# A change to a kernel

A Trainium2 kernel in raw Bass. Each change is traced through the code before it is run; then its result is given, and at the end why.

## The inputs

The reference program's inputs, by name, type and shape:

~~~text
x: float32 [6250, 256]
src: int32 [106250]
dst: int32 [106250]
edge_type_11: int32 [106250]
L0_gnn_weight: float32 [256, 256]
L0_gnn_bias: float32 [256]
L0_gnn_alpha: float32 [11, 1]
L0_mix_Wqkv: float32 [256, 768]
L0_mix_Wout: float32 [256, 256]
L0_mix_gamma: float32 [256]
L0_ffn_sW1: float32 [256, 256]
L0_ffn_sb1: float32 [256]
L0_ffn_sW2: float32 [256, 128]
L0_ffn_sb2: float32 [128]
L0_ffn_sW3: float32 [128, 256]
L0_ffn_sb3: float32 [256]
L0_ffn_eW1: float32 [4, 256, 128]
L0_ffn_eb1: float32 [4, 128]
L0_ffn_eW2: float32 [4, 128, 64]
L0_ffn_eb2: float32 [4, 64]
L0_ffn_eW3: float32 [4, 64, 256]
L0_ffn_eb3: float32 [4, 256]
L0_ffn_gW: float32 [256, 4]
L0_ffn_gb: float32 [4]
~~~

## The kernel

This version passes the check below. Parts that the changes do not touch are left out, as marked.

~~~python
from contextlib import ExitStack
import concourse.bass as bass
from concourse import mybir
F32 = mybir.dt.float32
I32 = mybir.dt.int32
ALU = mybir.AluOpType
ACT = mybir.ActivationFunctionType
AX = mybir.AxisListType
P = 128
EPS = 1e-5
HEADS = 8
COL_SHIFT, ROW_SHIFT, ID_BITS, REL_MASK = 4, 17, 13, 15
ID_MASK = (1 << ID_BITS) - 1
BIAS = 1 << 30
PAD_ROW = 8000
class Tally:
    def __init__(self, eng, sem):
        self.eng, self.sem, self.count, self.marks = eng, sem, 0, 0
    def mark(self, ins):
        ins.then_inc(self.sem, 1)
        self.count = self.count + 1
        self.marks += 1
    def settle(self):
        self.eng.wait_ge(self.sem, self.count)
class FinalUnits:
    def __init__(self, nc, eng, half_rows, unit_rows, units):
        self.nc, self.eng, self.half_rows = nc, eng, half_rows
        self.unit_rows, self.units = unit_rows, units
        self.begun = eng.alloc_register(f"units_begun_{eng.engine.name}")
        eng.reg_mov(self.begun, 0)
    def next(self):
        return self.eng.snap(self.begun, min_val=0, max_val=self.units - 1)
    def left(self):
        return self.eng.If(self.eng.snap(self.begun, min_val=0, max_val=self.units) < self.units)
    def run_left(self, unit):
        steps = 5
        with self.eng.Fori(0, self.units // steps):
            with self.left():
                with self.eng.Fori(0, steps):
                    with self.left():
                        unit(self.next())
    def begin(self):
        self.eng.reg_add(self.begun, self.begun, 1)
    def due(self, i):
        _, rows = self.nc.values_load_multi_w_load_instructions(
            self.half_rows[0:1, bass.ds(i * 2 - 1, 1)], engines=[self.eng.engine], min_val=0,
            max_val=self.unit_rows * self.units - 1,
            skip_runtime_bounds_check_because="clamped to the last node when unpacked, and rows are not negative")
        n = self.eng.snap(self.begun, min_val=0, max_val=self.units)
        return self.eng.If(n * self.unit_rows + (self.unit_rows - 1) < rows[0])
def either(eng, tallies, case, one, other):
    at = [(t.count, t.marks) for t in tallies]
    with eng.If(case):
        one()
    ends = [t.marks for t in tallies]
    for t, (count, marks) in zip(tallies, at):
        t.count, t.marks = count, marks
    with eng.Else():
        other()
    assert ends == [t.marks for t in tallies]
def repeat(eng, tally, body, first, end):
    start = tally.count
    body(first, False)
    per = tally.count - start
    with eng.Fori(first + 1, end) as i:
        if per:
            tally.count = i * per + (start - first * per)
        body(i, True)
    tally.count = start + per * (end - first)
def program(nc, x, src, dst, edge_type, gnn_w, gnn_b, alpha, wqkv, wout, gamma,
            sw1, sb1, sw2, sb2, sw3, sb3, ew1, eb1, ew2, eb2, ew3, eb3, gw, gb, out):
    N, D = x.shape
    E = src.shape[0]
    R = alpha.shape[0]
    K2 = D // P
    U = 125
    UNITS = N // U
    PAIRS = UNITS // 2
    DH = D // HEADS
    SCALE = float(DH) ** -0.5
    NE, EH1, EH2 = ew1.shape[0], ew1.shape[2], ew2.shape[2]
    assert N % (2 * U) == 0 and D == 256 and E % U == 0 and N < PAD_ROW < 1 << ID_BITS
    ECOLS = E // U
    NCOLS = N // U
    MSGS = 2 * E + N
    BITS = (MSGS - 1).bit_length()
    COLS = (1 << BITS) // P
    BLOCKS = COLS // P
    TILES = -(-MSGS // P)
    RING = 16
    HALF = RING // 2
    WINDOW = 64
    PAIR_ACC = 2
    BODIES = -(-TILES // RING)
    HALF_ACC = RING + 1
    BODY_ACC = 2 * HALF_ACC
    TILE_END = BODIES * RING + 1
    WIDE = -(-(N + P) // D) * D
    CHUNK = 10
    CHUNKS = UNITS // CHUNK
    GROUP = CHUNK // 2
    assert UNITS % CHUNK == 0 and UNITS * D <= K2 * WIDE and 4 * PAIRS < BODIES
    GT0 = D + U
    with ExitStack() as ctx:
        def sb(name, shape, dt=F32):
            return ctx.enter_context(nc.sbuf_tensor(name, shape, dt))
        def sem(name):
            return ctx.enter_context(nc.semaphore(name))
        ctx.enter_context(nc.allow_non_contiguous_dma(reason="bias columns of a few hundred elements"))
        xn_dram = nc.dram_tensor("xn_dram", (N, D), F32).ap()
        xnt_dram = nc.dram_tensor("xnt_dram", (P, UNITS, K2 * U), F32).ap()
        xb_dram = nc.dram_tensor("xb_dram", (N, D), F32).ap()
        base_dram = nc.dram_tensor("base_dram", (N, D), F32).ap()
        bank = [ctx.enter_context(nc.psum_tensor(f"bank{i}", [P, 512], F32)) for i in range(8)]
        wqkv_s = sb("wqkv_s", [P, K2, 3 * D])
# ... lines 116 to 123 left out
        gw_s = sb("gw_s", [P, K2, NE])
# ... lines 125 to 131 left out
        gb_b = sb("gb_b", [P, NE])
# ... lines 133 to 139 left out
        before = sb("before", [P, NE, NE])
# ... lines 141 to 148 left out
        xnt = sb("xnt", [P, 2, K2, U])
        t0 = sb("t0", [P, 2, D])
# ... lines 151 to 165 left out
        t3t = sb("t3t", [P, 2, K2, U])
# ... lines 167 to 221 left out
        q_q, q_sub, q_exp, q_norm, q_tr, q_trc, q_o, q_var, q_rstd, q_ln, q_base = (sem(n) for n in (
            "q_q", "q_shifted", "q_exp", "q_softmax", "q_transposed", "q_t", "q_mix", "q_var", "q_rstd",
            "q_layernorm", "q_base"))
# ... lines 225 to 250 left out
        NW = 20
# ... lines 252 to 285 left out
            def rows_of(u):
                return u * U if isinstance(u, int) else sp.snap(u * U)
            t = Tally(sp, s_order["sp"])
            def p1(c, warm):
                at = c * CHUNK if not warm else sp.snap(c * CHUNK)
                at5 = c * CHUNK + GROUP if not warm else sp.snap(c * CHUNK + GROUP)
                for g, a in ((0, at), (1, at5)):
                    sp.wait_ge(n_trc, c * CHUNK + GROUP * (g + 1))
                    sp.dma_start(xnt_dram[:, bass.ds(a, GROUP), :],
                                 xnt_ring[:, GROUP * g:GROUP * g + GROUP].rearrange("p m k n -> p m (k n)")
                                 ).then_inc(n_tstore[g], 16)
                sp.wait_ge(n_xn, c * CHUNK + CHUNK)
                sp.dma_start(xn_dram.rearrange("(u p) d -> p u d", p=U)[:, bass.ds(at, CHUNK), :],
                             x_all[0:U, bass.ds(at, CHUNK), :]).then_inc(n_store, 16)
            repeat(sp, t, p1, 0, CHUNKS)
            def xb(b, warm):
                at = [rows_of(2 * b + s) for s in range(2)]
                for s in range(2):
                    if warm:
                        sp.wait_ge(b_sum, 2 * b + s - 1)
                    sp.dma_start(xin[0:U, s], x[bass.ds(at[s], U), :]).then_inc(b_ld[s], 16)
                for s in range(2):
                    sp.wait_ge(b_sum, 2 * b + s + 1)
                    sp.dma_start(xb_dram[bass.ds(at[s], U), :], t2[0:U, s]).then_inc(b_st[s], 16)
# ... lines 310 to 313 left out
            def load_xnt(b, freed, count):
                at = 2 * b if isinstance(b, int) else sp.snap(2 * b)
                if count is not None:
                    sp.wait_ge(freed, count)
                sp.dma_start(xnt[:].rearrange("p s k n -> p s (k n)"),
                             xnt_dram[:, bass.ds(at, 2), :]).then_inc(s_tl, 16)
            def p2(b, warm):
                load_xnt(b, c_kv, 2 * b if warm else None)
            repeat(sp, t, p2, 0, PAIRS)
            load_xnt(0, c_kv, UNITS)
            def p3(b, warm):
                at = [rows_of(2 * b + s) for s in range(2)]
                if not isinstance(b, int) or b < PAIRS - 1:
                    load_xnt(b + 1, q_q, 2 * b + 2)
                for s in range(2):
                    if warm:
                        sp.wait_ge(q_base, 2 * b)
                    sp.dma_start(xin[0:U, s], xb_dram[bass.ds(at[s], U), :]).then_inc(s_xl[s], 16)
                for s in range(2):
                    sp.wait_ge(q_base, 2 * b + s + 1)
                    sp.dma_start(base_dram[bass.ds(at[s], U), :], t2[0:U, s]).then_inc(s_stored[s], 16)
# ... lines 335 to 340 left out
            def load_base(n):
                at = sp.snap(n * U)
                sp.wait_ge(q_base, n + UNITS)
                sp.dma_start(xin[0:U, 0], base_dram[bass.ds(at, U), :]).then_inc(s_xl[0], 16)
                final.begin()
# ... lines 346 to 352 left out
        def _(pool):
            t = Tally(pool, s_pl)
            t.mark(pool.memset(ident[:], 0.0))
            t.mark(pool.memset(ones[:], 1.0))
            t.mark(pool.memset(half_pow[:], -0.5))
            pool.memset(zeros[:], 0.0).then_inc(s_const, 1)
            t.mark(pool.memset(g5[:], 1.0))
            t.mark(pool.memset(before[:], 1.0))
            t.settle()
            pool.affine_select(out=ident[:], in_=ident[:], compare_op=ALU.not_equal, fill=1.0, base=0,
# ... lines 363 to 374 left out
            def xb(b, warm):
                for s in range(2):
                    if warm:
                        pool.wait_ge(b_st[s], 16 * b)
                    pool.wait_ge(b_ld[s], 16 * b + 16)
                    pool.tensor_tensor(t2[0:U, s], xin[0:U, s], gnnb_b[0:U], ALU.add).then_inc(b_sum, 1)
            repeat(pool, t, xb, 0, PAIRS)
            pool.wait_ge(n_store, 16 * CHUNKS)
# ... lines 383 to 387 left out
            def gathers(i, warm):
                for j in range(RING):
                    if j % HALF == 0:
                        t.settle()
                        pool.wait_ge(g_idx, 2 * i + j // HALF + 1)
                        t.mark(pool.tensor_tensor(carrier[0:1], half_pow[0:1], half_pow[0:1], ALU.add))
                    pool.indirect_dma_start(gath[:, j], None, xn_dram[:, :],
                                            bass.IndirectOffsetOnAxis(ap=cols[:, j:j + 1], axis=0)).then_inc(g_in[j], 16)
            repeat(pool, t, gathers, 0, BODIES)
        @block.scalar
        def _(act):
# ... lines 399 to 401 left out
            def p1(c, warm):
                for m in range(CHUNK + 1):
                    u = c * CHUNK + m
                    if m < CHUNK:
                        act.wait_ge(n_xn, u + 1)
                        if warm or m >= 2:
                            act.wait_ge(n_tr, u - 1)
                        act.copy(t0[0:U, m % 2], x_all[0:U, bass.ds(u, 1), :].rearrange("p a d -> p (a d)")
                                 ).then_inc(n_cp, 1)
                    if m >= 1:
# ... lines 412 to 429 left out
            def p2(b, warm):
                for s in range(2):
                    u = 2 * b + s
                    act.wait_ge(c_kv, u + 1)
                    if warm:
                        act.wait_ge(c_ctx, u - 1)
                    act.activation(t0[0:U, s], bank[4 + s][0:U, 0:D], ACT.Exp).then_inc(c_exp, 1)
                    act.copy(t1[0:U, s], bank[4 + s][0:U, D:2 * D]).then_inc(c_v, 1)
            repeat(act, t, p2, 0, PAIRS)
            def p3(b, warm):
                for s in range(2):
                    u = 2 * b + s
                    act.wait_ge(q_sub, u + 1)
                    if warm:
                        act.wait_ge(q_tr, u - 1)
                    for h in range(HEADS):
                        last = act.activation(t0[0:U, s, h * DH:(h + 1) * DH], bank[4 + s][0:U, h * DH:(h + 1) * DH],
                                              ACT.Exp, bias=head[0:U, s, 2, h:h + 1])
                    last.then_inc(q_exp, 1)
                for s in range(2):
                    u = 2 * b + s
                    act.wait_ge(q_tr, u + 1)
                    if warm:
                        act.wait_ge(q_o, u - 1)
                    act.copy(h1t[:, s], bank[4 + s][:, 0:K2 * U].rearrange("p (k n) -> p k n", k=K2)).then_inc(q_trc, 1)
            repeat(act, t, p3, 0, PAIRS)
            final = FinalUnits(nc, act, half_row, U, UNITS)
            def weights_out(n):
                act.wait_ge(f_gt, n)
                act.copy(g5t[:, 0], bank[5][0:NE + 1, GT0:GT0 + U]).then_inc(f_gtc, 1)
            def result_out(n):
                at = n * U - U if isinstance(n, int) else act.snap(nc.s_assert_within(n * U - U, 0, N - U))
                act.wait_ge(f_res, n)
                act.dma_start(out[bass.ds(at, U), :], t2[0:U, 0]).then_inc(s_stored[0], 16)
            def gate_part(n):
                act.wait_ge(f_zn, n)
                act.copy(t1[0:U, 1], t1[0:U, 0]).then_inc(f_keep, 1)
                act.wait_ge(f_2, n)
                act.activation(h2t[:, 0], bank[5][:, D:D + U], ACT.Relu, bias=sb2_s[:, 0:1]).then_inc(f_h2, 1)
                act.wait_ge(f_gl, n)
                act.activation(gs[0:U, 0, 1], gs[0:U, 0, 0], ACT.Exp).then_inc(f_ge, 1)
                act.wait_ge(f_p, n)
                act.activation(gs[0:U, 0, 4], gs[0:U, 0, 3], ACT.Exp).then_inc(f_pe, 1)
                weights_out(n)
            def unit(acc, n):
                act.wait_ge(g_acc, acc)
                act.copy(xnt[:, 0], agg[:, :, bass.ds(n * U, U)]).then_inc(f_ag, 1)
                with act.If(n > 0):
                    gate_part(n)
                act.wait_ge(f_tr, n + 1)
                act.copy(t3t[:, 0], bank[4][:, D:D + K2 * U].rearrange("p (k n) -> p k n", k=K2)).then_inc(f_znt, 1)
                act.wait_ge(f_h, n + 1)
                for k in range(K2):
# ... lines 483 to 491 left out
            with act.Fori(2 * PAIRS, BODIES) as i:
                with final.due(i):
                    n = final.next()
                    unit(BODY_ACC * i - HALF_ACC, n)
            final.run_left(lambda n: unit(BODY_ACC * BODIES, n))
            gate_part(UNITS)
            result_out(UNITS)
        @block.vector
        def _(dve):
            t = Tally(dve, s_v)
            def do(ins):
                t.mark(ins)
                t.settle()
            V = nc.vector
            dve.wait_ge(s_const, 7)
            dve.wait_ge(s_w, 16 * (NW + 1))
            for b in range(7):
                t.mark(V.tensor_scalar(bit_i[:, b:b + 1], iota_p[:], b, 1, ALU.logical_shift_right, ALU.bitwise_and))
            t.mark(V.memset(kmax[:], -3.0e38))
            t.mark(V.tensor_scalar(spread[:].rearrange("e q p -> e (q p)"),
                                   expert_i[:].rearrange("e q h g -> e (q h g)"), 0.0, None, ALU.is_equal))
            t.settle()
            do(V.tensor_scalar(sign[:], bit_i[:], -2.0, 1.0, ALU.mult, ALU.add))
            V.memset(ctx_t[:], 0.0).then_inc(s_constv, 1)
            dve.wait_ge(s_e, 48)
            A, B = sort_a, sort_b
            Ai, Bi = A[:].bitcast(I32), B[:].bitcast(I32)
            pad = BIAS | PAD_ROW << ROW_SHIFT | R
            t.mark(V.memset(Ai, pad))
            do(V.tensor_scalar(typ_s[0:U], typ_s[0:U], BIAS, None, ALU.bitwise_or))
            for row, col, c0 in ((src_s, dst_s, 0), (dst_s, src_s, ECOLS)):
                do(V.tensor_scalar(mid_s[0:U], col[0:U], COL_SHIFT, None, ALU.logical_shift_left))
                do(V.tensor_tensor(mid_s[0:U], mid_s[0:U], typ_s[0:U], ALU.bitwise_or))
                do(V.tensor_scalar(Ai[0:U, c0:c0 + ECOLS], row[0:U], ROW_SHIFT, None, ALU.logical_shift_left))
                do(V.tensor_tensor(Ai[0:U, c0:c0 + ECOLS], Ai[0:U, c0:c0 + ECOLS], mid_s[0:U], ALU.bitwise_or))
            own = Ai[0:U, 2 * ECOLS:2 * ECOLS + NCOLS]
            do(V.tensor_scalar(own, node_s[0:U], ROW_SHIFT, BIAS | R, ALU.logical_shift_left, ALU.bitwise_or))
            do(V.tensor_scalar(node_s[0:U], node_s[0:U], COL_SHIFT, None, ALU.logical_shift_left))
            do(V.tensor_tensor(own, own, node_s[0:U], ALU.bitwise_or))
            do(V.tensor_scalar(A[:], A[:], sign[:, 0:1], None, ALU.mult))
            buf = [A, B]
            at = 0
            nready = 0
            def compare(j, k, negated=False, ready=False):
                nonlocal at, nready
                todo = []
                def pick(y, x0, x1, op):
                    todo.append((y, x0, x1, op))
                a, o = buf[at], buf[1 - at]
                i = 1 << j
                if k is None:
                    va, vo = (z[:].rearrange("p (o t i) -> p o t i", t=2, i=i) for z in (a, o))
                    pick(vo[:, :, 0], va[:, :, 0], va[:, :, 1], ALU.min)
                    pick(vo[:, :, 1], va[:, :, 0], va[:, :, 1], ALU.max)
                else:
                    m = 1 << (k - j - 1)
                    va, vo = (z[:].rearrange("p (o d m t i) -> p o d m t i", d=2, m=m, t=2, i=i) for z in (a, o))
# ... lines 549 to 567 left out
            def turn():
                nonlocal at, nturn
                signs = turns[nturn][1]
                for q in range(2, 4):
                    dve.wait_ge(s_turn, 4 * nturn + q + 1)
                    for lo, hi, sc in signs[q]:
                        t.mark(V.tensor_scalar(buf[1 - at][:, lo:hi], bank[q][:, lo - 512 * q:hi - 512 * q], sc, None,
                                               ALU.mult))
                t.settle()
                nturn += 1
                dve.wait_ge(s_eva, 2 * nturn)
                at = 1 - at
# ... lines 580 to 596 left out
            do(V.scalar_tensor_tensor(var, var, 1.0 / D, dif, ALU.mult, ALU.add))
            V.tensor_scalar(var, var, EPS, None, ALU.add).then_inc(n_var, 1)
            dve.wait_ge(n_rstd, 1)
            KLAG = 4
            def p1(c, warm):
                for m in range(CHUNK + KLAG):
                    u = c * CHUNK + m
                    if m < CHUNK:
                        xu = x_all[0:U, bass.ds(u, 1)].rearrange("p a d -> p (a d)")
                        V.tensor_scalar(xu, xu, mean_all[0:U, bass.ds(u, 1)], rstd_all[0:U, bass.ds(u, 1)],
                                        ALU.subtract, ALU.mult).then_inc(n_xn, 1)
                    if m >= KLAG:
                        dve.wait_ge(n_kt, u - KLAG + 1)
                        dve.wait_ge(n_kmax, u - KLAG)
                        V.tensor_tensor(kmax[:], bank[3 + (m - KLAG) % 5][:, 0:K2 * U].rearrange("p (k n) -> p k n", k=K2),
                                        kmax[:], ALU.max).then_inc(n_kmax, 1)
            repeat(dve, t, p1, 0, CHUNKS)
            dve.wait_ge(n_kmax, UNITS)
            do(V.tensor_reduce(nkmax[:], kmax[:], AX.X, ALU.max))
            V.tensor_scalar(nkmax[:], nkmax[:], -1.0, None, ALU.mult).then_inc(m_neg, 1)
            for k in range(8, BITS + 1):
                turn()
# ... lines 619 to 625 left out
            S, T = buf[at], buf[1 - at]
# ... lines 627 to 634 left out
            do(V.tensor_tensor(pairs[:, :, 0], pairs[:, :, 0], pairs[:, :, 1], ALU.max))
            do(V.tensor_scalar(wide[:], pairs[:, :, 0], float(WINDOW), None, ALU.is_ge))
            dve.wait_ge(n_zero, 1)
            for s in range(2):
                dve.wait_ge(n_tstore[s], 16 * CHUNKS)
            tmp = gath_flat[:, 0:COLS]
            for r in range(R):
                if r == 0:
                    do(V.tensor_scalar(wgt[:], Ti, 0.0, alpha_b[:, 0:1], ALU.is_equal, ALU.mult))
                else:
                    do(V.tensor_scalar(tmp, Ti, float(r), alpha_b[:, r:r + 1], ALU.is_equal, ALU.mult))
                    do(V.tensor_tensor(wgt[:], wgt[:], tmp, ALU.add))
            def unpack_cols(tile0, j0):
                V.tensor_scalar(cols[:, j0:j0 + HALF], Si[:, bass.ds(tile0, HALF)], COL_SHIFT, ID_MASK,
                                ALU.logical_shift_right, ALU.bitwise_and).then_inc(g_idx, 1)
            unpack_cols(0, 0)
            unpack_cols(HALF, HALF)
            def rows_from(table, at, count):
                _, vals = nc.values_load_multi_w_load_instructions(
                    table[0:1, bass.ds(at, count)], engines=[dve.engine], min_val=0, max_val=N - 1,
                    skip_runtime_bounds_check_because="clamped to the last node when unpacked, and rows are not negative")
                return vals
            def one_hot(i, j, r0, width):
                tile = RING * i + j
                V.tensor_scalar(hot[:, j, 0:width], nodes[:, bass.ds(r0, width)], row_f[:, bass.ds(tile, 1)],
                                wgt[:, bass.ds(tile, 1)], ALU.is_equal, ALU.mult).then_inc(g_hot, 1)
            def add_window(b, r0, width):
                window = agg[:, :, bass.ds(r0, width)]
                return V.tensor_tensor(window, bank[b][:, 0:K2 * width].rearrange("p (k n) -> p k n", k=K2), window,
                                       ALU.add)
            def accumulate_half(i, half, r0):
                dve.wait_ge(g_mm, RING * i + HALF * (half + 1))
                if half or not isinstance(i, int) or i > 0:
                    dve.wait_ge(g_acc, BODY_ACC * i + HALF_ACC * half)
                add_window(half, r0, WINDOW).then_inc(g_acc, HALF_ACC)
            def narrow_body(i, started, beside):
                rows = rows_from(half_row, 2 * i - 1 if started else 2 * i, 3 if started else 2)
                for j in range(RING):
                    if j == PAIR_ACC and started:
                        accumulate_half(i - 1, 1, rows[0])
                        unpack_cols(RING * i + HALF, HALF)
                    if j == HALF + PAIR_ACC:
                        accumulate_half(i, 0, rows[-2])
                        unpack_cols(RING * i + RING, 0)
                    one_hot(i, j, rows[-1] if j >= HALF else rows[-2], WINDOW)
                    if j in beside:
                        beside[j]()
            def wide_body(i, started, beside):
                if started:
                    accumulate_half(i - 1, 1, rows_from(half_row, 2 * i - 1, 1)[0])
                    unpack_cols(RING * i + HALF, HALF)
                for q in range(0, RING, 4):
                    rows = rows_from(first, RING * i + q, 4)
                    for j in range(q, q + 4):
                        one_hot(i, j, rows[j - q], P)
                        dve.wait_ge(g_mm, RING * i + j + 1)
                        if j or started:
                            dve.wait_ge(g_acc, BODY_ACC * i + j)
                        add_window(j % 2, rows[j - q], P).then_inc(g_acc, 1)
                        if j == HALF - 1:
                            unpack_cols(RING * i + RING, 0)
                dve.wait_ge(g_acc, BODY_ACC * i + RING)
                V.memset(bank[1][:, 0:K2 * WINDOW], 0.0).then_inc(g_acc, 1)
                for j in sorted(beside):
                    beside[j]()
            def is_narrow(i):
                _, vals = nc.values_load_multi_w_load_instructions(
                    wide[0:1, bass.ds(i, 1)], engines=[dve.engine], min_val=0, max_val=1,
                    skip_runtime_bounds_check_because="made by a comparison")
                return vals[0] < 1
            def gather_body(i, started, beside, tallies):
                either(dve, tallies, is_narrow(i), lambda: narrow_body(i, started, beside),
                       lambda: wide_body(i, started, beside))
            repeat(dve, t, lambda i, warm: gather_body(i, warm, {}, [t]), 0, PAIRS)
            dve.wait_ge(c_end, K2)
            for h in range(HEADS):
                k, p0 = h // 4, DH * (h % 4)
                t.mark(V.tensor_copy(ctx_t[p0:p0 + DH, k, p0:p0 + DH], bank[6 + k][p0:p0 + DH, h * DH:(h + 1) * DH]))
            for k in range(K2):
                t.mark(V.reciprocal(ksum_r[:, k:k + 1], bank[6 + k][:, D:D + 1]))
            t.settle()
            V.tensor_scalar(ksum_r[:], ksum_r[:], SCALE, None, ALU.mult).then_inc(w_ctx, 1)
            dve.wait_ge(w_ctx, 1)
            dve.wait_ge(w_mm, 1)
            for k in range(K2):
                V.tensor_scalar(mix_w[:, k], bank[4][:, k * D:k * D + D], ksum_r[:, k:k + 1], None,
                                ALU.mult).then_inc(w_done, 1)
            def moments(t, units):
                def do(ins):
                    t.mark(ins)
                    t.settle()
                for q, unit in enumerate(units):
                    t.mark(V.bn_stats(stats[0:U, q], unit))
                t.settle()
                w = len(units)
                st = stats[0:U, 0:w]
                mean, var, dif = mv[0:U, 0:w, 0], mv[0:U, 0:w, 1], mdif[0:U, 0:w]
                t.mark(V.tensor_tensor(mean, st[:, :, 1], st[:, :, 4], ALU.add))
                t.mark(V.tensor_tensor(dif, st[:, :, 1], st[:, :, 4], ALU.subtract))
                do(V.tensor_tensor(var, st[:, :, 2], st[:, :, 5], ALU.add))
                t.mark(V.tensor_scalar(mean, mean, 0.5, None, ALU.mult))
                do(V.scalar_tensor_tensor(dif, dif, 0.25, dif, ALU.mult, ALU.mult))
                do(V.scalar_tensor_tensor(var, var, 1.0 / D, dif, ALU.mult, ALU.add))
                do(V.tensor_scalar(var, var, EPS, None, ALU.add))
                y, a = rstd[0:U, 0:w, 0], newton[0:U, 0:w]
                do(V.tensor_scalar(y.bitcast(I32), var.bitcast(I32), 1, None, ALU.logical_shift_right))
                do(V.tensor_scalar(y.bitcast(I32), y.bitcast(I32), -1.0, float(0x5F3759DF), ALU.mult, ALU.add))
                for _ in range(3):
                    do(V.tensor_tensor(a, y, y, ALU.mult))
                    do(V.scalar_tensor_tensor(a, a, -0.5, var, ALU.mult, ALU.mult))
                    do(V.scalar_tensor_tensor(y, a, 1.5, y, ALU.add, ALU.mult))
            def mix_norm(b):
                for s in range(2):
                    dve.wait_ge(q_o, 2 * b + s + 1)
                moments(t, [bank[6][0:U, 0:D], bank[7][0:U, 0:D]])
                for s in range(2):
                    V.scalar_tensor_tensor(t1[0:U, s], bank[6 + s][0:U, 0:D], mv[0:U, s, 0:1], gamma_b[0:U],
                                           ALU.subtract, ALU.mult).then_inc(q_ln, 1)
                dve.wait_ge(q_ln, 2 * b + 2)
                for s in range(2):
                    dve.wait_ge(s_xl[s], 16 * b + 16)
                    dve.wait_ge(s_stored[s], 16 * b)
                    V.scalar_tensor_tensor(t2[0:U, s], t1[0:U, s], rstd[0:U, s], xin[0:U, s], ALU.mult,
                                           ALU.add).then_inc(q_base, 1)
            def p3_steps(b, warm):
                def heads_max():
                    for s in range(2):
                        q = bank[4 + s][0:U, 0:D].rearrange("p (h d) -> p h d", h=HEADS)
                        dve.wait_ge(q_q, 2 * b + s + 1)
                        t.mark(V.tensor_reduce(head[0:U, s, 0], q, AX.X, ALU.max))
                    t.settle()
                    for s in range(2):
                        V.tensor_scalar(head[0:U, s, 2], head[0:U, s, 0], -1.0, None, ALU.mult).then_inc(q_sub, 1)
                def heads_scale():
                    for s in range(2):
                        e = t0[0:U, s].rearrange("p (h d) -> p h d", h=HEADS)
                        dve.wait_ge(q_exp, 2 * b + s + 1)
                        do(V.tensor_reduce(head[0:U, s, 0], e, AX.X, ALU.add))
                        do(V.reciprocal(head[0:U, s, 1], head[0:U, s, 0]))
                        V.tensor_tensor(e, e, head[0:U, s, 1].unsqueeze(2).to_broadcast([U, HEADS, DH]),
                                        ALU.mult).then_inc(q_norm, 1)
                steps = {9: heads_max, 15: heads_scale}
                if warm:
                    steps[12] = lambda: mix_norm(b - 1)
                return steps
            gather_body(PAIRS, True, p3_steps(0, False), [t])
            repeat(dve, t, lambda i, warm: gather_body(i, True, p3_steps(i - PAIRS, True), [t]), PAIRS + 1, 2 * PAIRS)
            mix_norm(PAIRS - 1)
            final = FinalUnits(nc, dve, half_row, U, UNITS)
            f = Tally(dve, f_order)
            V.memset(carrier[64:65], 0.0).then_inc(f_keep, 1)
            HEAD_STEPS, GATE_STEPS = 19, 12
            fg = Tally(dve, f_gate_order)
            V.memset(carrier[96:97], 0.0).then_inc(f_gate_order, GATE_STEPS)
            def experts(n):
                dve.wait_ge(f_2, n)
                for q in range(NE // 2):
                    last = V.tensor_scalar(e2t[:, 0, q], bank[7][:, q * U:q * U + U], eb2_s[:, q:q + 1], 0.0,
                                           ALU.add, ALU.max)
                last.then_inc(f_e2, 1)
                dve.wait_ge(f_e2, n)
                dve.wait_ge(f_gb, n)
                V.tensor_tensor(e2g[:, 0], e2t[:, 0], bank[3][:, 0:2 * U].rearrange("p (q n) -> p q n", q=2),
                                ALU.mult).then_inc(f_e2g, 1)
            def result(n):
                dve.wait_ge(f_o, n)
                dve.wait_ge(f_keep, n + 1)
                dve.wait_ge(s_stored[0], n * 16 + (16 * PAIRS - 16))
                V.tensor_tensor(t2[0:U, 0], bank[2][0:U, D:2 * D], t1[0:U, 1], ALU.add).then_inc(f_res, 1)
            def residual(n):
                assert f.marks % HEAD_STEPS == 0
                f.count = n * HEAD_STEPS
                dve.wait_ge(f_keep, n + 1)
                dve.wait_ge(f_y, n + 1)
                dve.wait_ge(s_xl[0], n * 16 + (16 * PAIRS + 16))
                V.tensor_tensor(t1[0:U, 0], bank[4][0:U, 0:D], xin[0:U, 0], ALU.add).then_inc(q_base, 1)
                dve.wait_ge(q_base, n + (UNITS + 1))
                moments(f, [t1[0:U, 0]])
                V.tensor_scalar(t0[0:U, 0], t1[0:U, 0], mv[0:U, 0, 0:1], rstd[0:U, 0], ALU.subtract,
                                ALU.mult).then_inc(f_zn, 1)
            def gates(n):
                def do(ins):
                    fg.mark(ins)
                    fg.settle()
                assert fg.marks % GATE_STEPS == 0
                fg.count = n * GATE_STEPS
                g = gs[0:U, 0]
                h = head[0:U, 0, 0]
                dve.wait_ge(f_log, n)
                do(V.tensor_tensor(g[:, 0], bank[2][0:U, 0:NE], gb_b[0:U], ALU.add))
                do(V.tensor_reduce(h[:, 0:1], g[:, 0], AX.X, ALU.max))
                V.tensor_scalar(g[:, 0], g[:, 0], h[:, 0:1], None, ALU.subtract).then_inc(f_gl, 1)
                dve.wait_ge(f_ge, n)
                do(V.tensor_reduce(h[:, 0:1], g[:, 1], AX.X, ALU.add))
                do(V.reciprocal(h[:, 1:2], h[:, 0:1]))
                V.tensor_scalar(g[:, 3], g[:, 1], h[:, 1:2], None, ALU.mult).then_inc(f_p, 1)
                dve.wait_ge(f_p, n)
                mine = g[:, 3].unsqueeze(2).to_broadcast([U, NE, NE])
                other = g[:, 3].unsqueeze(1).to_broadcast([U, NE, NE])
                sq = gsq[0:U, 0]
                fg.mark(V.tensor_tensor(sq[:, 0], other, mine, ALU.is_gt))
                do(V.tensor_tensor(sq[:, 1], other, mine, ALU.is_equal))
                do(V.tensor_tensor(sq[:, 1], sq[:, 1], before[0:U], ALU.mult))
                do(V.tensor_tensor(sq[:, 2], sq[:, 1], sq[:, 0], ALU.add))
                do(V.tensor_reduce(g[:, 5], sq[:, 2], AX.X, ALU.add))
                dve.wait_ge(f_pe, n)
                do(V.scalar_tensor_tensor(g[:, 6], g[:, 5], 1.5, g[:, 4], ALU.is_lt, ALU.mult))
                do(V.tensor_reduce(h[:, 2:3], g[:, 6], AX.X, ALU.add))
                do(V.reciprocal(h[:, 3:4], h[:, 2:3]))
                V.tensor_scalar(g5[0:U, 0, 0:NE], g[:, 6], h[:, 3:4], None, ALU.mult).then_inc(f_g, 1)
            def after_first(n, step):
                def run():
                    with dve.If(n > 0):
                        step(n)
                return run
            def unit_steps(n):
                return {4: after_first(n, gates), 9: lambda: residual(n), 12: after_first(n, experts),
                        15: after_first(n, result)}
            with dve.Fori(2 * PAIRS, BODIES) as i:
                with final.due(i):
                    n = final.next()
                    gather_body(i, True, unit_steps(n), [f, fg])
                    final.begin()
                with dve.Else():
                    gather_body(i, True, {}, [])
            accumulate_half(BODIES - 1, 1, rows_from(half_row, 2 * BODIES - 1, 1)[0])
            def rest(n):
                steps = unit_steps(n)
                for j in sorted(steps):
                    steps[j]()
                final.begin()
            final.run_left(rest)
            gates(UNITS)
            experts(UNITS)
            result(UNITS)
        @block.tensor
        def _(pe):
            M = nc.tensor.matmul
            pe.wait_ge(s_const, 7)
            pe.wait_ge(s_w, 16 * (NW + 1))
            def turn_unit(src_ap, s, to, o, done):
                for k in range(K2):
                    last = pe.transpose(to[:, o + k * U:o + k * U + U], src_ap[:, k * P:(k + 1) * P], ident[0:U, 0:U])
                last.then_inc(done, 1)
            t = Tally(pe, s_order["pe"])
            def p1(c, warm):
                for m in range(CHUNK + 1):
                    u = c * CHUNK + m
                    if m < CHUNK:
                        pe.wait_ge(n_cp, u + 1)
                        if warm or m >= 2:
                            pe.wait_ge(n_trc, u - 1)
                        turn_unit(t0[0:U, m % 2], 0, bank[m % 2], 0, n_tr)
                    if m >= 1:
                        pe.wait_ge(n_trc, u)
                        if warm or m >= 6:
                            pe.wait_ge(n_kmax, u - 5)
                        for f in range(K2):
                            for k in range(K2):
                                last = M(bank[3 + (m - 1) % 5][:, f * U:f * U + U],
                                         wqkv_s[:, k, D + f * P:D + f * P + P], xnt_ring[:, m - 1, k],
                                         start=(k == 0), stop=(k == K2 - 1))
                        last.then_inc(n_kt, 1)
# ... lines 898 to 903 left out
            for n, (to, _) in enumerate(turns):
                pe.wait_ge(s_key, n + 1)
                for q in range(4):
# ... lines 907 to 909 left out
                    last.then_inc(s_turn, 1)
            def narrow_body(i, started, beside):
                for j in range(RING):
                    tile = RING * i + j
                    half = j // HALF
                    if j in beside:
                        beside[j]()
                    pe.wait_ge(g_in[j], 16 * i + 16)
                    pe.wait_ge(g_hot, tile + 1)
                    if j % HALF == 0 and started:
                        pe.wait_ge(g_acc, BODY_ACC * i - HALF_ACC * (1 - half))
                    elif j == 0:
                        pe.wait_ge(s_eva, 2 * len(turns))
                    for k in range(K2):
                        last = M(bank[half][:, k * WINDOW:(k + 1) * WINDOW], gath[:, j, k * P:(k + 1) * P],
                                 hot[:, j, 0:WINDOW], start=(j % HALF == 0 and k == 0), stop=(j % HALF == HALF - 1),
                                 skip_group_check=True)
                    if j % HALF == HALF - 1:
                        last.then_inc(g_mm, HALF)
            def wide_body(i, started, beside):
                for j in range(RING):
                    tile = RING * i + j
                    pe.wait_ge(g_in[j], 16 * i + 16)
                    pe.wait_ge(g_hot, tile + 1)
                    if started or j >= 2:
                        pe.wait_ge(g_acc, BODY_ACC * i + max(j - 1, 0))
                    elif j == 0:
                        pe.wait_ge(s_eva, 2 * len(turns))
                    for k in range(K2):
                        last = M(bank[j % 2][:, k * P:(k + 1) * P], gath[:, j, k * P:(k + 1) * P], hot[:, j],
                                 start=True, stop=True)
                    last.then_inc(g_mm, 1)
                for j in sorted(beside):
                    beside[j]()
            def sums(i, started, beside):
                _, vals = nc.values_load_multi_w_load_instructions(
                    wide[0:1, bass.ds(i, 1)], engines=[pe.engine], min_val=0, max_val=1,
                    skip_runtime_bounds_check_because="made by a comparison")
                either(pe, [], vals[0] < 1, lambda: narrow_body(i, started, beside),
                       lambda: wide_body(i, started, beside))
            def p2_steps(b, warm):
                def kv():
                    pe.wait_ge(s_tl, 16 * b + 16)
                    for s in range(2):
# ... lines 954 to 956 left out
                        for k in range(K2):
                            M(bank[4 + s][0:U, D:2 * D], xnt[:, s, k], wqkv_s[:, k, 2 * D:3 * D], start=(k == 0),
                              stop=(k == K2 - 1))
                        for k in range(K2):
                            M(bank[4 + s][0:U, 0:D], xnt[:, s, k], wqkv_s[:, k, D:2 * D], start=(k == 0), stop=False)
                        M(bank[4 + s][0:U, 0:D], ones[0:1, 0:U], nkrow[:].rearrange("p k n -> p (k n)"), start=False,
                          stop=True).then_inc(c_kv, 1)
                def context():
                    for s in range(2):
                        u = 2 * b + s
                        pe.wait_ge(c_exp, u + 1)
                        pe.wait_ge(c_v, u + 1)
                        for k in range(K2):
                            M(bank[6 + k][:, 0:D], t1[0:U, s, k * P:(k + 1) * P], t0[0:U, s],
                              start=not warm and s == 0, stop=False, skip_group_check=True)
                            last = M(bank[6 + k][:, D:D + 1], t0[0:U, s, k * P:(k + 1) * P], ones[0:U, 0:1],
                                     start=False, stop=False, skip_group_check=True)
                        last.then_inc(c_ctx, 1)
                return {1: kv, 9: context}
            pe.wait_ge(g_idx, 2)
            repeat(pe, t, lambda i, warm: sums(i, warm, p2_steps(i, warm)), 0, PAIRS)
            for k in range(K2):
                M(bank[6 + k][:, 0:D], zeros[:], b5_s[0:1], start=False, stop=True, skip_group_check=True)
                M(bank[6 + k][:, D:D + 1], zeros[:], ones[0:1, 0:1], start=False, stop=True,
                  skip_group_check=True).then_inc(c_end, 1)
            pe.wait_ge(w_ctx, 1)
            pe.wait_ge(s_constv, 1)
            for k in range(K2):
                last = M(bank[4][:, k * D:k * D + D], ctx_t[:, k], wout_s[:, k], start=True, stop=True)
            last.then_inc(w_mm, 1)
            pe.wait_ge(w_done, K2)
            def p3_steps(b, warm):
                def query():
                    pe.wait_ge(s_tl, 16 * (PAIRS + 1) + 16 * b)
                    for s in range(2):
                        if warm:
                            pe.wait_ge(q_trc, 2 * b + s - 1)
                        for k in range(K2):
                            last = M(bank[4 + s][0:U, 0:D], xnt[:, s, k], wqkv_s[:, k, 0:D], start=(k == 0),
                                     stop=(k == K2 - 1))
                        last.then_inc(q_q, 1)
                def turn_query():
                    for s in range(2):
                        pe.wait_ge(q_norm, 2 * b + s - 1)
                        turn_unit(t0[0:U, s], s, bank[4 + s], 0, q_tr)
                def mix():
                    for s in range(2):
                        pe.wait_ge(q_trc, 2 * b + s - 1)
                        for k in range(K2):
                            last = M(bank[6 + s][0:U, 0:D], h1t[:, s, k], mix_w[:, k], start=(k == 0),
                                     stop=(k == K2 - 1))
                        last.then_inc(q_o, 1)
                return {0: turn_query, 3: mix, 6: query} if warm else {6: query}
            repeat(pe, t, lambda i, warm: sums(i, True, p3_steps(i - PAIRS, warm)), PAIRS, 2 * PAIRS)
            last_steps = p3_steps(PAIRS, True)
            last_steps[0]()
            last_steps[3]()
            final = FinalUnits(nc, pe, half_row, U, UNITS)
            def turn_weights(n):
                pe.wait_ge(f_g, n)
                pe.wait_ge(f_h2, n)
                pe.transpose(bank[5][0:NE + 1, GT0:GT0 + U], g5[0:U, 0], ident[0:U, 0:U]).then_inc(f_gt, 1)
            def spread_weights(n):
                pe.wait_ge(f_gtc, n)
                for q in range(NE // 2):
                    last = M(bank[3][:, q * U:q * U + U], spread[:, q], g5t[0:NE, 0], start=True, stop=True)
                last.then_inc(f_gb, 1)
            def mlp_out(n):
                pe.wait_ge(f_e2g, n)
                M(bank[2][0:U, D:2 * D], h2t[:, 0], sw3_s[:], start=True, stop=False)
                M(bank[2][0:U, D:2 * D], g5t[:, 0], b5_s[:], start=False, stop=False)
                for q in range(NE // 2):
                    last = M(bank[2][0:U, D:2 * D], e2g[:, 0, q], ew3_s[:, q], start=False, stop=(q == 1))
                last.then_inc(f_o, 1)
            def graph_out(n):
                pe.wait_ge(f_ag, n + 1)
                for k in range(K2):
                    last = M(bank[4][0:U, 0:D], xnt[:, 0, k], gnnw_s[:, k], start=(k == 0), stop=(k == K2 - 1))
                last.then_inc(f_y, 1)
            def turn_z(n):
                pe.wait_ge(f_zn, n + 1)
                turn_unit(t0[0:U, 0], 0, bank[4], D, f_tr)
            def first_layers(n):
                pe.wait_ge(f_znt, n + 1)
                for k in range(K2):
                    last = M(bank[2][0:U, 0:NE], t3t[:, 0, k], gw_s[:, k], start=(k == 0), stop=(k == K2 - 1))
                last.then_inc(f_log, 1)
                for p in range(K2):
                    for k in range(K2):
                        M(bank[5][:, p * U:p * U + U], sw1_s[:, k, p * P:p * P + P], t3t[:, 0, k],
                          start=(k == 0), stop=(k == K2 - 1))
                for e in range(NE):
                    for k in range(K2):
                        last = M(bank[6][:, e * U:e * U + U], ew1_s[:, k, e], t3t[:, 0, k], start=(k == 0),
                                 stop=(k == K2 - 1))
                last.then_inc(f_h, 1)
            def second_layers(n):
                pe.wait_ge(f_relu, n)
                for k in range(K2):
                    M(bank[5][:, D:D + U], sw2_s[:, k], h1t[:, 0, k], start=(k == 0), stop=(k == K2 - 1))
                for e in range(NE):
                    p0 = EH2 * (e % 2)
                    last = M(bank[7][p0:p0 + EH2, (e // 2) * U:(e // 2) * U + U], ew2_s[:, e], e1t[:, 0, e],
                             start=True, stop=True)
                last.then_inc(f_2, 1)
            def after_first(n, step):
                def run():
                    with pe.If(n > 0):
                        step(n)
                return run
            def unit_steps(n):
                return {0: after_first(n, second_layers), 1: lambda: graph_out(n), 5: after_first(n, turn_weights),
                        7: after_first(n, spread_weights), 10: lambda: turn_z(n), 13: lambda: first_layers(n),
                        15: after_first(n, mlp_out)}
            with pe.Fori(2 * PAIRS, BODIES) as i:
                with final.due(i):
                    n = final.next()
                    sums(i, True, unit_steps(n))
                    final.begin()
                with pe.Else():
                    sums(i, True, {})
            def rest(n):
                steps = unit_steps(n)
                for j in sorted(steps):
                    steps[j]()
                final.begin()
            final.run_left(rest)
            second_layers(UNITS)
            turn_weights(UNITS)
            spread_weights(UNITS)
            mlp_out(UNITS)
_INS = ["x", "src", "dst", "edge_type_11", "L0_gnn_weight", "L0_gnn_bias", "L0_gnn_alpha", "L0_mix_Wqkv",
        "L0_mix_Wout", "L0_mix_gamma", "L0_ffn_sW1", "L0_ffn_sb1", "L0_ffn_sW2", "L0_ffn_sb2", "L0_ffn_sW3",
        "L0_ffn_sb3", "L0_ffn_eW1", "L0_ffn_eb1", "L0_ffn_eW2", "L0_ffn_eb2", "L0_ffn_eW3", "L0_ffn_eb3",
        "L0_ffn_gW", "L0_ffn_gb"]
def kernel(**inputs):
# ... lines 1093 to 1098 left out
    for name in _INS:
        a = _np.ascontiguousarray(inputs[name])
        arrays[f"in_{name}_dram"] = a
        args.append(nc.dram_tensor(f"in_{name}_dram", a.shape, _mybir.dt.from_np(a.dtype), kind="ExternalInput").ap())
    shape = inputs["x"].shape
    args.append(nc.dram_tensor("out_0_dram", shape, _mybir.dt.float32, kind="ExternalOutput").ap())
    program(nc, *args)
    r = _run(nc, [arrays], core_ids=[0])
    return r.results[0]["out_0_dram"]
~~~

## The check

Each version is built for the chip and then run in the instruction-level simulator with its race detector on. The run must end, and the outputs must be finite and agree with the reference within bounds. A version can fail by a data race, a semaphore race, a deadlock, NaN or inf, wrong values, a read of memory that it has not written, or a refusal by the build. The simulator fills memory that was never written with NaN and refuses most reads of bytes that still belong to an earlier tile.

## Change 1, to the kernel above

~~~diff
--- before.py
+++ after.py
@@ -443,7 +443,7 @@
                     if warm:
                         act.wait_ge(q_tr, u - 1)
                     for h in range(HEADS):
-                        last = act.activation(t0[0:U, s, h * DH:(h + 1) * DH], bank[4 + s][0:U, h * DH:(h + 1) * DH],
+                        last = act.activation(t0[0:U, s, h * DH:(h + 1) * DH], bank[2 + s][0:U, h * DH:(h + 1) * DH],
                                               ACT.Exp, bias=head[0:U, s, 2, h:h + 1])
                     last.then_inc(q_exp, 1)
                 for s in range(2):
@@ -733,9 +733,9 @@
                 t.mark(V.tensor_tensor(dif, st[:, :, 1], st[:, :, 4], ALU.subtract))
                 do(V.tensor_tensor(var, st[:, :, 2], st[:, :, 5], ALU.add))
                 t.mark(V.tensor_scalar(mean, mean, 0.5, None, ALU.mult))
+                t.mark(V.tensor_scalar(var, var, 1.0 / D, EPS, ALU.mult, ALU.add))
                 do(V.scalar_tensor_tensor(dif, dif, 0.25, dif, ALU.mult, ALU.mult))
-                do(V.scalar_tensor_tensor(var, var, 1.0 / D, dif, ALU.mult, ALU.add))
-                do(V.tensor_scalar(var, var, EPS, None, ALU.add))
+                do(V.tensor_tensor(var, var, dif, ALU.add))
                 y, a = rstd[0:U, 0:w, 0], newton[0:U, 0:w]
                 do(V.tensor_scalar(y.bitcast(I32), var.bitcast(I32), 1, None, ALU.logical_shift_right))
                 do(V.tensor_scalar(y.bitcast(I32), y.bitcast(I32), -1.0, float(0x5F3759DF), ALU.mult, ALU.add))
@@ -759,7 +759,7 @@
             def p3_steps(b, warm):
                 def heads_max():
                     for s in range(2):
-                        q = bank[4 + s][0:U, 0:D].rearrange("p (h d) -> p h d", h=HEADS)
+                        q = bank[2 + s][0:U, 0:D].rearrange("p (h d) -> p h d", h=HEADS)
                         dve.wait_ge(q_q, 2 * b + s + 1)
                         t.mark(V.tensor_reduce(head[0:U, s, 0], q, AX.X, ALU.max))
                     t.settle()
@@ -773,9 +773,9 @@
                         do(V.reciprocal(head[0:U, s, 1], head[0:U, s, 0]))
                         V.tensor_tensor(e, e, head[0:U, s, 1].unsqueeze(2).to_broadcast([U, HEADS, DH]),
                                         ALU.mult).then_inc(q_norm, 1)
-                steps = {9: heads_max, 15: heads_scale}
+                steps = {5: heads_max, 13: heads_scale}
                 if warm:
-                    steps[12] = lambda: mix_norm(b - 1)
+                    steps[9] = lambda: mix_norm(b - 1)
                 return steps
             gather_body(PAIRS, True, p3_steps(0, False), [t])
             repeat(dve, t, lambda i, warm: gather_body(i, True, p3_steps(i - PAIRS, True), [t]), PAIRS + 1, 2 * PAIRS)
@@ -821,7 +821,7 @@
                 g = gs[0:U, 0]
                 h = head[0:U, 0, 0]
                 dve.wait_ge(f_log, n)
-                do(V.tensor_tensor(g[:, 0], bank[2][0:U, 0:NE], gb_b[0:U], ALU.add))
+                do(V.tensor_tensor(g[:, 0], bank[3][0:U, D:D + NE], gb_b[0:U], ALU.add))
                 do(V.tensor_reduce(h[:, 0:1], g[:, 0], AX.X, ALU.max))
                 V.tensor_scalar(g[:, 0], g[:, 0], h[:, 0:1], None, ALU.subtract).then_inc(f_gl, 1)
                 dve.wait_ge(f_ge, n)
@@ -848,7 +848,7 @@
                         step(n)
                 return run
             def unit_steps(n):
-                return {4: after_first(n, gates), 9: lambda: residual(n), 12: after_first(n, experts),
+                return {4: after_first(n, gates), 9: lambda: residual(n), 10: after_first(n, experts),
                         15: after_first(n, result)}
             with dve.Fori(2 * PAIRS, BODIES) as i:
                 with final.due(i):
@@ -926,6 +926,8 @@
                                  skip_group_check=True)
                     if j % HALF == HALF - 1:
                         last.then_inc(g_mm, HALF)
+                if RING in beside:
+                    beside[RING]()
             def wide_body(i, started, beside):
                 for j in range(RING):
                     tile = RING * i + j
@@ -990,9 +992,9 @@
                     pe.wait_ge(s_tl, 16 * (PAIRS + 1) + 16 * b)
                     for s in range(2):
                         if warm:
-                            pe.wait_ge(q_trc, 2 * b + s - 1)
+                            pe.wait_ge(q_exp, 2 * b + s - 1)
                         for k in range(K2):
-                            last = M(bank[4 + s][0:U, 0:D], xnt[:, s, k], wqkv_s[:, k, 0:D], start=(k == 0),
+                            last = M(bank[2 + s][0:U, 0:D], xnt[:, s, k], wqkv_s[:, k, 0:D], start=(k == 0),
                                      stop=(k == K2 - 1))
                         last.then_inc(q_q, 1)
                 def turn_query():
@@ -1006,11 +1008,11 @@
                             last = M(bank[6 + s][0:U, 0:D], h1t[:, s, k], mix_w[:, k], start=(k == 0),
                                      stop=(k == K2 - 1))
                         last.then_inc(q_o, 1)
-                return {0: turn_query, 3: mix, 6: query} if warm else {6: query}
+                return {0: query, 2: turn_query, 5: mix} if warm else {0: query}
             repeat(pe, t, lambda i, warm: sums(i, True, p3_steps(i - PAIRS, warm)), PAIRS, 2 * PAIRS)
             last_steps = p3_steps(PAIRS, True)
-            last_steps[0]()
-            last_steps[3]()
+            last_steps[2]()
+            last_steps[5]()
             final = FinalUnits(nc, pe, half_row, U, UNITS)
             def turn_weights(n):
                 pe.wait_ge(f_g, n)
@@ -1039,7 +1041,7 @@
             def first_layers(n):
                 pe.wait_ge(f_znt, n + 1)
                 for k in range(K2):
-                    last = M(bank[2][0:U, 0:NE], t3t[:, 0, k], gw_s[:, k], start=(k == 0), stop=(k == K2 - 1))
+                    last = M(bank[3][0:U, D:D + NE], t3t[:, 0, k], gw_s[:, k], start=(k == 0), stop=(k == K2 - 1))
                 last.then_inc(f_log, 1)
                 for p in range(K2):
                     for k in range(K2):
@@ -1066,8 +1068,8 @@
                 return run
             def unit_steps(n):
                 return {0: after_first(n, second_layers), 1: lambda: graph_out(n), 5: after_first(n, turn_weights),
-                        7: after_first(n, spread_weights), 10: lambda: turn_z(n), 13: lambda: first_layers(n),
-                        15: after_first(n, mlp_out)}
+                        7: after_first(n, spread_weights), 10: lambda: turn_z(n), 13: after_first(n, mlp_out),
+                        RING: lambda: first_layers(n)}
             with pe.Fori(2 * PAIRS, BODIES) as i:
                 with final.due(i):
                     n = final.next()
~~~

### Trace

1. Hunks in order.
- ACT p3: the Exp source moves from bank[4+s] to bank[2+s]; q_sub, q_tr, q_exp unchanged.
- `moments`: var scaling and EPS are fused into one `t.mark`, then `var + dif`; the mark count changes, touching tallies `t` (s_v) and `f` (f_order).
- DVE `heads_max` reads bank[2+s].
- DVE p3 slots become 5, 9, 13.
- `gates` reads logits from bank[3][0:U, 256:256+NE].
- DVE `experts` moves from slot 12 to 10.
- PE `narrow_body` runs `beside[RING]` after the loop.
- PE `query` writes bank[2+s] and waits on q_exp instead of q_trc.
- PE p3 order becomes query 0, turn_query 2, mix 5; the tail calls keys 2 and 5.
- `first_layers` writes logits to bank[3] columns 256 onward.
- PE final slots: mlp_out 13, first_layers RING.

2. `moments`, mark count. `HEAD_STEPS = 19` and `residual` has `assert f.marks % HEAD_STEPS == 0`. Old count for one unit: bn_stats 1; mean, dif, var 3 (total 4); mean×0.5, dif, var/D+dif, +EPS 4 (total 8); two seed steps (10); 3×3 Newton steps (19). This matches the constant. New count: 1, then 3 (4), then mean×0.5, var scale, dif, var+dif, again 4 (8), then 2 and 9: 19. The old block had mark, do, do, do; the new has mark, mark, do, do. Both are four instructions, so the count stays 19 and the assert holds.

3. `moments`, ordering and value. The new `t.mark(var×1/D+EPS)` reads var, written by `do(V.tensor_tensor(var, st2, st5))`, already settled. The following `do(dif...)` settles on the full count, covering both marks before `var + dif`. The value is var/D + EPS + dif, the same sum in another order.

4. First use of banks 2 and 3 by `query` (b=0). Earlier DVE users: `turn` reads bank[2], bank[3]; p1 kmax reads bank[3+..]. PE passes `pe.wait_ge(w_done, K2)` before p3, and DVE increments w_done after these. Are those earlier DVE reads complete? `turn` ends with `t.settle()`, p1 with `dve.wait_ge(n_kmax, UNITS)`. Both are settled before w_done is raised. ACT's share of the turn is covered by `dve.wait_ge(s_eva, ...)`.

5. `query` for warm b, overwriting bank[2+s]. Readers of pair b-1: `heads_max` (DVE) and the Exp (ACT). The wait is q_exp ≥ 2b+s-1; unit 2(b-1)+s raises q_exp to 2b+s-1. For b=1: s=0 needs 1, s=1 needs 2. The increment sits on the last of eight activations; the Trainium skill, "PSUM — Partial Sum Buffer", states ScalarE's queue is strict FIFO, and the same `last.then_inc` line predates the change. The Exp waited on q_sub, raised after `t.settle()` on the max reads, so DVE's reads precede it too.

6. Bank[4+s] now holds only transposes in p3. `turn_query(b)` writes it after q_norm ≥ 2b+s-1; the previous reader is ACT's h1t copy for pair b-2. PE's `mix` in body b-1 waited q_trc ≥ 2(b-1)+s-1, which is that copy, and PE's sequencer passed that wait earlier. For the first transpose (b=1), the previous reader is the mix_w copy, covered by w_done.

7. `mix(b)` writes bank[6+s]; previous readers are `mix_norm(b-2)` on DVE in body b-1, slot 9. Old order: mix_norm at 12, heads_scale at 15. New: 9 then 13, still before. Chain: mix_norm does `dve.wait_ge(q_ln, 2b+2)` after its bank reads, heads_scale(b-1) then raises q_norm, PE's turn_query(b) waits for it, mix follows. Ordered.

8. Deadlock in p3, body b. PE slot 0 `query` runs before tile 0; it needs s_tl (SP's load after q_q ≥ 2b, from body b-1) and q_exp of b-1 (ACT, after DVE slot 5 of b-1 and q_tr from body b-1). Slot 2 needs q_norm from DVE slot 13 of body b-1; DVE reaches it needing g_mm of half 0 of b-1 and q_o from PE slot 5 of b-1. DVE slot 5 needs q_q from PE slot 0. DVE slot 9 needs q_o from PE slot 5, needing g_hot of tiles 0 to 4 and g_acc from accumulate at j=10 of the earlier body: present. ACT's order (exp b, copy b after q_tr from body b+1, exp b+1) fits. In a wide body PE runs query, turn, mix after its tiles, each depending only on body b-1. No cycle.

9. Transition into the final phase. Bank[3] logits for n=0 and bank[2] use follow the last Exp: PE's tail turn_query waits q_norm, which follows q_exp. Ordered.

10. Bank[3] in the final phase. Logits at columns 256 to 256+NE, spread output at 0 to 250: disjoint bytes, one bank, so order is needed by bank. Accesses: first_layers(n) writes at the end of body n; gates(n+1) reads after f_log ≥ n+1; spread(n+1) writes after f_gtc, which follows f_g from gates; experts(n+1) reads after f_gb. first_layers(n+1) must follow experts(n+1): PE's mlp_out(n+1) at slot 13 waits `f_e2g ≥ n+1`, raised by that read, and precedes RING. For sorted keys 13 < 16, so wide bodies and `rest` keep the order. For n=0 there is no experts. The `start=True` in bank[3] clears bits only; every group there is opened and closed without interleaving.

11. Bank[2] now holds only mlp_out. mlp_out(n) overwrites what result(n-1) read. DVE runs result(n-1) at slot 15 of the earlier body without a settle on f_res; before f_e2g it runs gates(n) with `fg.settle()` steps. ACT's `result_out` placement is in the left-out lines of `unit`. In the old code first_layers(n) wrote bank[2] after f_znt, through residual(n), which likewise follows result(n-1) by DVE queue position and later self-waits. Here the chain is later DVE completions (f_g, f_e2g) on the FIFO VectorE queue, with several settled instructions between. For mlp_out(UNITS), gates and experts again lie between.

12. Deadlock in the final phase. DVE `experts(n)` at slot 10 needs f_2 (PE slot 0) and f_gb (PE slot 7, needing f_gtc from ACT gate_part, f_g from DVE slot 4). At j=10 DVE first accumulates half 0, needing PE tiles 0 to 7, all before PE slot 10. PE slot 10 needs f_zn from slot 9; slot 13 needs f_e2g from slot 10 and g_hot to 12. DVE slot 15 needs f_o from slot 13. first_layers needs f_znt from ACT after f_tr. DVE's next j=2 accumulate needs g_mm from tile 15, raised before RING. No cycle.

13. Operands shared with mlp_out moving earlier. It reads h2t, g5t, e2g, all written for n before f_e2g or f_gtc. first_layers writes bank[5] columns 0 to 250 after ACT's weights_out (f_gtc) and h2t read (f_h2), and bank[6] after second_layers waited f_relu. ACT's next h2t write follows f_2 from second_layers, which is issued after mlp_out; the PSUM page states matmuls complete in program order.

14. Weighing. No count breaks, no cycle appears, values are unchanged. The riskiest new access is the logits write into bank[3] beside experts' read, closed by `pe.wait_ge(f_e2g, n)` in mlp_out ahead of RING. The bank[2] rewrite rests on DVE completion order, a lesser risk. The version should pass.

Verdict before the run: it passes the check (chance of passing: 80 in 100).

### Result

The version passed the check.

## Why change 1 passed

A near version failed with a data race:

~~~text
PsumBankConflict: PSUM bank conflict (core 0): DVE READ(bank2) and the earlier PE WRITE(bank2) both use PSUM bank 2, partitions 0-31, and nothing orders them: the earlier instruction is PE instruction #3127 and engine DVE is only synchronized with PE instructions through #3119.
Prior Instruction I-8532 :  PE Matmult out=[dt.float32@bank2_set:[[512, 125], [1, 4]]] in=[dt.float32@gw_s_set+4:[[8, 128], [1, 4]], dt.float32@t3t_set+125:[[500, 128], [1, 125]]] start_tensor_calc=False stop_tensor_calc=True tile_size=(128, 128) tile_position=(0, 0)  update:S[f_logits]++1
[cut]
~~~

From that version to this one:

~~~diff
--- before.py
+++ after.py
@@ -822,5 +822,5 @@
                 h = head[0:U, 0, 0]
                 dve.wait_ge(f_log, n)
-                do(V.tensor_tensor(g[:, 0], bank[2][0:U, 0:NE], gb_b[0:U], ALU.add))
+                do(V.tensor_tensor(g[:, 0], bank[3][0:U, D:D + NE], gb_b[0:U], ALU.add))
                 do(V.tensor_reduce(h[:, 0:1], g[:, 0], AX.X, ALU.max))
                 V.tensor_scalar(g[:, 0], g[:, 0], h[:, 0:1], None, ALU.subtract).then_inc(f_gl, 1)
@@ -1042,5 +1042,5 @@
                 pe.wait_ge(f_znt, n + 1)
                 for k in range(K2):
-                    last = M(bank[2][0:U, 0:NE], t3t[:, 0, k], gw_s[:, k], start=(k == 0), stop=(k == K2 - 1))
+                    last = M(bank[3][0:U, D:D + NE], t3t[:, 0, k], gw_s[:, k], start=(k == 0), stop=(k == K2 - 1))
                 last.then_inc(f_log, 1)
                 for p in range(K2):
~~~

The risk was the slot change in PE's `unit_steps`. In the starting kernel `first_layers` (13) ran before `mlp_out` (15), so `dve.wait_ge(f_o, n)` in `result` also covered the logit write into bank[2]. Now `mlp_out` is at 13 and `first_layers` at RING, so that wait no longer covers it.

The near version kept the logits at `bank[2][0:U, 0:NE]`. The message names the write with `update:S[f_logits]++1`, PE #3127. It does not name the DVE read, which is likely `result` reading `bank[2][0:U, D:2 * D]`. The ids fit: if #3119 raises `f_o`, tiles 13 to 15 give six matmuls and the logits two, reaching #3127.

The columns are disjoint, but the Trainium skill, "PSUM — Partial Sum Buffer", states that two engines in one bank and quadrant collide whatever the addresses. The message agrees.

In `bank[3][0:U, D:D + NE]` every pair is ordered. The read in `experts` raises `f_e2g`, and `pe.wait_ge(f_e2g, n)` in `mlp_out` precedes `first_layers`. `gates` waits on `f_log`. `spread_weights` waits on `f_gtc`, which follows `f_g` from `gates`. This version on the chip: not run.

The trace in hindsight. Step 10 decided it: it ordered bank[3] by bank and closed the logit write with `pe.wait_ge(f_e2g, n)`. Step 11 saw bank[2] left to `mlp_out` but missed that the move was required, since `f_o` no longer covers `first_layers`.

Step 8 is false in "each depending only on body b-1": `mix` waits on `q_trc`, raised by ACT's copy after `turn_query` of body b itself. No cycle follows.

Step 1 is false in "the mark count changes": step 2's recount, 19 before and after, is right. Step 6 is true of bank[4] only: `mix_w` is read from bank[4], while the previous reader of bank[5] is ACT's copy in p2, covered by `pe.wait_ge(c_v, u + 1)` in `context`.

Step 4 (`s_eva`) and step 13 (`f_relu`) rested on increments in left-out lines. The pass settles step 11's doubt about the bank[2] rewrite for the simulator only.

To carry over. When a change swaps the order of two matmul groups that share a PSUM bank, check whether a reader's wait on the formerly later group was also what covered the earlier one. Recheck every user of that bank, and of any bank an output moves to, by bank and quadrant rather than by column.
